# Moving the low-part split of the first two experts' GELU outputs from GpSimd to VectorE in the final MoE-only iteration

A Trainium2 kernel in raw Bass, reviewed for correctness before it was run.

## The reference

~~~python
import numpy as np
import jax
import jax.numpy as jnp
def _softmax(x, axis=-1):
    return jax.nn.softmax(x, axis=axis)
def _gelu(x):
    return jax.nn.gelu(x, approximate=True)
def _silu(x):
    return jax.nn.silu(x)
def _sigmoid(x):
    return jax.nn.sigmoid(x)
def _layernorm(x, axis=-1, eps=1e-5):
    m = jnp.mean(x, axis=axis, keepdims=True)
    v = jnp.var(x, axis=axis, keepdims=True)
    return (x - m) / jnp.sqrt(v + eps)
def _scatter_add(tgt, idx, src, axis=0):
    return tgt.at[idx].add(src)
def _segment_sum(src, seg, n):
    return jax.ops.segment_sum(src, seg, n)
kernel_name = 'mk_adj_ffn_d1_adj_256_28a5c7'
def setup_inputs(seed: int = 0):
    np.random.seed(seed)
    _w = jnp.asarray
    def _rec_inputs():
        import jax
        import jax.numpy as jnp
        _gk = jax.random.key(seed)
        x = -0.0002928 + 1 * jax.random.normal(jax.random.fold_in(_gk, 1), (128, 128, 256), jnp.float32)
        _w = (1.0 + jnp.arange(128, dtype=jnp.float32)) ** -0.5
        _w = _w / _w.mean()
        _pij = jnp.clip(0.03125 * _w[:, None] * _w[None, :], 0.0, 1.0)
        _a = jax.random.uniform(jax.random.fold_in(_gk, 2), (128, 128, 128)) < _pij
        _a = jnp.logical_or(_a, jnp.swapaxes(_a, -1, -2))
        _a = jnp.logical_or(_a, jnp.eye(128, dtype=bool))
        _af = _a.astype(jnp.float32)
        _af = _af * jax.random.uniform(jax.random.fold_in(_gk, 3), (128, 128, 128), jnp.float32, 0.05, 1)
        adj = _af
        return x, adj
    x, adj = _rec_inputs()
    def _L0_gnn_setup():
        import jax, jax.numpy as jnp
        import numpy as np
        B, N, D, H = (8, 2048, 256, 1024)
        RMS_EPS = 1e-06
        def _rmsnorm(h, w, eps=RMS_EPS):
            var = jnp.mean(jnp.square(h), axis=-1, keepdims=True)
            return h * jax.lax.rsqrt(var + eps) * w
        key = jax.random.key(seed)
        ks = jax.random.split(key, 5)
        x = jax.random.normal(ks[0], (B, N, D), dtype=jnp.float32)
        adjacency = jax.random.uniform(ks[1], (B, N, N), dtype=jnp.float32)
        epsilon = jnp.zeros((), dtype=jnp.float32)
        W1 = jax.random.normal(ks[2], (D, H), dtype=jnp.float32) * (1.0 / np.sqrt(D))
        b1 = jnp.zeros((H,), dtype=jnp.float32)
        rms_weight = jnp.ones((H,), dtype=jnp.float32)
        W2 = jax.random.normal(ks[3], (H, D), dtype=jnp.float32) * (1.0 / np.sqrt(H))
        b2 = jnp.zeros((D,), dtype=jnp.float32)
        return {'x': x, 'adjacency': adjacency, 'epsilon': epsilon, 'W1': W1, 'b1': b1, 'rms_weight': rms_weight, 'W2': W2, 'b2': b2}
    _L0_gnn_all = _L0_gnn_setup()
    _L0_gnn_in = {k: v for k, v in _L0_gnn_all.items() if k in ('epsilon', 'W1', 'b1', 'rms_weight', 'W2', 'b2', )}
    del _L0_gnn_all
    def _L0_ffn_setup():
        import jax, jax.numpy as jnp
        import numpy as np
        NUM_EXPERTS = 8
        TOP_K = 2
        B, S, D = (8, 8192, 256)
        def _moe(tokens, router_w, w1, b1, w2, b2):
            N = tokens.shape[0]
            E = router_w.shape[0]
            logits = tokens.astype(jnp.float32) @ router_w.astype(jnp.float32).T
            probs = jax.nn.softmax(logits, axis=-1)
            rw, re = jax.lax.top_k(probs, TOP_K)
            if TOP_K > 1:
                rw = rw / jnp.maximum(rw.sum(-1, keepdims=True), 1e-12)
            rw = rw.astype(tokens.dtype)
            combine = jnp.zeros((N, E), tokens.dtype).at[jnp.arange(N)[:, None], re].set(rw)
            out = tokens
            for e in range(E):
                h = jax.nn.gelu(tokens @ w1[e] + b1[e], approximate=False)
                y = h @ w2[e] + b2[e]
                out = out + combine[:, e:e + 1] * y
            return out
        key = jax.random.key(seed)
        ks = jax.random.split(key, 4)
        scale = 1.0 / np.sqrt(D).astype(np.float32)
        return {'input_embeddings': jax.random.normal(ks[0], (B, S, D), jnp.float32), 'router_w': jax.random.normal(ks[1], (NUM_EXPERTS, D), jnp.float32) * scale, 'w1': jax.random.normal(ks[2], (NUM_EXPERTS, D, D), jnp.float32) * scale, 'b1': jnp.zeros((NUM_EXPERTS, D), jnp.float32), 'w2': jax.random.normal(ks[3], (NUM_EXPERTS, D, D), jnp.float32) * scale, 'b2': jnp.zeros((NUM_EXPERTS, D), jnp.float32)}
    _L0_ffn_all = _L0_ffn_setup()
    _L0_ffn_in = {k: v for k, v in _L0_ffn_all.items() if k in ('router_w', 'w1', 'b1', 'w2', 'b2', )}
    del _L0_ffn_all
    return {
        "x": x,
        "adj": adj,
        "L0_gnn_epsilon": _L0_gnn_in["epsilon"],
        "L0_gnn_W1": _L0_gnn_in["W1"],
        "L0_gnn_b1": _L0_gnn_in["b1"],
        "L0_gnn_rms_weight": _L0_gnn_in["rms_weight"],
        "L0_gnn_W2": _L0_gnn_in["W2"],
        "L0_gnn_b2": _L0_gnn_in["b2"],
        "L0_ffn_router_w": _L0_ffn_in["router_w"],
        "L0_ffn_w1": _L0_ffn_in["w1"],
        "L0_ffn_b1": _L0_ffn_in["b1"],
        "L0_ffn_w2": _L0_ffn_in["w2"],
        "L0_ffn_b2": _L0_ffn_in["b2"],
    }
def reference(x, adj, L0_gnn_epsilon, L0_gnn_W1, L0_gnn_b1, L0_gnn_rms_weight, L0_gnn_W2, L0_gnn_b2, L0_ffn_router_w, L0_ffn_w1, L0_ffn_b1, L0_ffn_w2, L0_ffn_b2):
    import jax
    import jax.numpy as jnp
    def _L0_gnn_ref(x, adjacency, epsilon, W1, b1, rms_weight, W2, b2):
        import jax, jax.numpy as jnp
        import numpy as np
        B, N, D, H = (8, 2048, 256, 1024)
        RMS_EPS = 1e-06
        def _rmsnorm(h, w, eps=RMS_EPS):
            var = jnp.mean(jnp.square(h), axis=-1, keepdims=True)
            return h * jax.lax.rsqrt(var + eps) * w
        neighbor_sum = jnp.einsum('bnm,bmd->bnd', adjacency, x)
        agg = epsilon * x + neighbor_sum
        h = jnp.einsum('bnd,dh->bnh', agg, W1) + b1
        h = jax.nn.silu(_rmsnorm(h, rms_weight))
        out = jnp.einsum('bnh,hd->bnd', h, W2) + b2
        return out
    def _L0_ffn_ref(input_embeddings, router_w, w1, b1, w2, b2):
        import jax, jax.numpy as jnp
        import numpy as np
        NUM_EXPERTS = 8
        TOP_K = 2
        B, S, D = (8, 8192, 256)
        def _moe(tokens, router_w, w1, b1, w2, b2):
            N = tokens.shape[0]
            E = router_w.shape[0]
            logits = tokens.astype(jnp.float32) @ router_w.astype(jnp.float32).T
            probs = jax.nn.softmax(logits, axis=-1)
            rw, re = jax.lax.top_k(probs, TOP_K)
            if TOP_K > 1:
                rw = rw / jnp.maximum(rw.sum(-1, keepdims=True), 1e-12)
            rw = rw.astype(tokens.dtype)
            combine = jnp.zeros((N, E), tokens.dtype).at[jnp.arange(N)[:, None], re].set(rw)
            out = tokens
            for e in range(E):
                h = jax.nn.gelu(tokens @ w1[e] + b1[e], approximate=False)
                y = h @ w2[e] + b2[e]
                out = out + combine[:, e:e + 1] * y
            return out
        b, s, d = input_embeddings.shape
        tokens = input_embeddings.reshape(b * s, d)
        return _moe(tokens, router_w, w1, b1, w2, b2).reshape(b, s, d)
    x = x + _L0_gnn_ref(_layernorm(x, axis=-1), adj, L0_gnn_epsilon, L0_gnn_W1, L0_gnn_b1, L0_gnn_rms_weight, L0_gnn_W2, L0_gnn_b2)
    x = x + _L0_ffn_ref(_layernorm(x, axis=-1), L0_ffn_router_w, L0_ffn_w1, L0_ffn_b1, L0_ffn_w2, L0_ffn_b2)
    return x
_drawn_inputs = setup_inputs
def setup_inputs(seed=0):
    import zlib
    import numpy as np
    out = dict(_drawn_inputs(seed))
    spreads = {'L0_gnn_b1': (0.0, 0.1),
     'L0_gnn_rms_weight': (1.0, 0.2),
     'L0_gnn_b2': (0.0, 0.1),
     'L0_ffn_b1': (0.0, 0.356),
     'L0_ffn_b2': (0.0, 0.1)}
    factors = {}
    for name, (base, spread) in spreads.items():
        noise = np.random.default_rng([zlib.crc32(name.encode()), seed]).standard_normal(out[name].shape)
        drawn = base * np.exp(spread * noise) if base else spread * noise
        out[name] = jnp.asarray(drawn.astype(out[name].dtype))
    for name, factor in factors.items():
        out[name] = (out[name] * factor).astype(out[name].dtype)
    return out
~~~

## The kernel before

This version passed the check below.

Parts that the change does not touch are left out, as marked.

~~~python
from contextlib import ExitStack
import concourse.bass as bass
from concourse import mybir
F32 = mybir.dt.float32
F32R = mybir.dt.float32r
U32 = mybir.dt.uint32
ALU = mybir.AluOpType
ACT = mybir.ActivationFunctionType
AX_X = mybir.AxisListType.X
P = 128
LN_EPS = 1e-5
RMS_EPS = 1e-6
def _events(NJ, NE, NT):
    ev = {}
    ev["bank"] = ([("logits", "moe")] + [(f"h{j}", "gnn") for j in range(NJ)]
                  + [("adjT", "next"), ("ss", "gnn"), ("rms", "gnn"),
                     ("combT", "moe"), ("b2_0", "moe"), ("b2_1", "moe"), ("agg00", "next"), ("agg01", "next"),
                     ("agg10", "next"), ("agg11", "next"), ("xT0", "gnn"), ("xT1", "gnn")])
    ev["hidden"] = [(f"{e}_{f}", "moe") for e in range(NE) for f in range(2)]
    ev["expert"] = [(f"{e}_{y}", "moe") for e in range(NE) for y in range(2)]
    ev["w2"] = [(f"{j}", "gnn") for j in range(NJ)]
    ev["gelu"] = [(f"{e}_{f}", "moe") for e in range(NE) for f in range(2)]
    ev["gelu_hi"] = [(f"{e}_{f}", "moe") for e in range(NE) for f in range(2)]
    ev["h_even"] = [(f"{j}", "gnn") for j in range(0, NJ, 2)]
    ev["sq"] = [(f"{j}", "gnn") for j in range(NJ)]
# ... lines 26 to 50 left out
    ev["pow"] = [("exp0", "moe"), ("a", "next"), ("exp1", "moe"), ("rms", "gnn"), ("b", "gnn")]
    ev["gelu_lo"] = [(f"{e}_{f}", "moe") for e in range(NE) for f in range(2)]
    ev["sumsq"] = [(f"{j}", "gnn") for j in range(1, NJ)]
    ev["xb"] = [("x", "next")]
    ev["acc0"] = [("xn2", "gnn")]
    return ev
def gnn_moe_kernel(nc, x, adj, eps, W1, b1, rms_w, W2, b2, router_w, w1, eb1, w2, eb2, out):
    NB, N, D = x.shape
    H = W1.shape[1]
    NE = router_w.shape[0]
    GB = 4
    T = GB * N
    NG = NB // GB
    NT = T // P
    KC = D // P
    NA = 3
    NJ = H // P
    assert (N, D, T, KC) == (P, 256, 512, 2)
    EV = _events(NJ, NE, NT)
    H_SEM = ["h_even", "h_odd"]
    def parts(i):
        return [n for n, on in (("next", -1 <= i < NG - 1), ("gnn", 0 <= i < NG), ("moe", 1 <= i <= NG)) if on]
    def count(sem, what, i):
        names = [n for n, _ in EV[sem]]
        where = names.index(what)
        part = EV[sem][where][1]
        if part not in parts(i):
            assert i < 2
            return 0
# ... lines 80 to 83 left out
    class Step:
        def __init__(self, n, k=None):
            self.n, self.k = n, k
        def back(self, d):
            return Step(self.n - d, self.k)
        def at(self, f):
# ... lines 90 to 93 left out
            return f(self.n) + self.k * slope
        def has(self, part):
            return part in parts(self.n)
    with ExitStack() as ctx:
        def sb(name, shape, dt=F32):
            return ctx.enter_context(nc.sbuf_tensor(name, shape, dt))
# ... lines 100 to 110 left out
        ROWS = 2 * NJ + 2 * KC * NE
# ... lines 112 to 137 left out
        xT_hi, xT_lo = sb("xT_hi", [P, KC, T], F32R), sb("xT_lo", [P, KC, T], F32R)
        gelu = sb("gelu", [P, 2, T])
        gelu_hi, gelu_lo = sb("gelu_hi", [P, 2, KC, T], F32R), sb("gelu_lo", [P, 2, KC, T], F32R)
        stats = sb("stats", [P, 2, NT, 6])
        mean_var = sb("mean_var", [P, 2, NT, 2])
# ... lines 143 to 163 left out
        def bank(name):
            return ctx.enter_context(nc.psum_tensor(name, [P, 512], F32))
        A = [bank("A0"), bank("A1")]
        O = [bank("O0"), bank("O1")]
        HB = [bank("H0"), bank("H1")]
        Y = [bank("Y0"), bank("Y1")]
        BANK_OF = {"logits": 0, **{f"h{j}": (j + 1) % 2 for j in range(NJ)}, "ss": 1, "combT": 0,
                   "adjT": 0, "rms": 1, "b2_0": 0, "b2_1": 0, **{f"agg{c}{g}": g for c in range(2) for g in range(2)}, "xT0": 0, "xT1": 1}
        S = {name: ctx.enter_context(nc.semaphore(f"s_{name}")) for name in EV}
        s_x = [ctx.enter_context(nc.semaphore(f"s_x{p}")) for p in range(2)]
        s_adj = ctx.enter_context(nc.semaphore("s_adj_in"))
        s_out = [ctx.enter_context(nc.semaphore(f"s_out{p}")) for p in range(2)]
        s_small = ctx.enter_context(nc.semaphore("s_small"))
        s_const = ctx.enter_context(nc.semaphore("s_const"))
        s_stage = [ctx.enter_context(nc.semaphore(f"s_stage{p}")) for p in range(2 + NE)]
        s_whi = ctx.enter_context(nc.semaphore("s_whi"))
        s_wlo = [ctx.enter_context(nc.semaphore(f"s_wlo{n}")) for n in range(2 + NE)]
        s_eps = ctx.enter_context(nc.semaphore("s_eps"))
        s_passed = ctx.enter_context(nc.semaphore("s_passed"))
        s_wr = ctx.enter_context(nc.semaphore("s_wr"))
        s_turned = ctx.enter_context(nc.semaphore("s_turned"))
        s_cols = ctx.enter_context(nc.semaphore("s_cols"))
        s_ones = ctx.enter_context(nc.semaphore("s_ones"))
        s_eb2 = ctx.enter_context(nc.semaphore("s_eb2"))
        s_halfw = ctx.enter_context(nc.semaphore("s_halfw"))
        def wait(eng, sem, what, it):
            v = it.at(lambda i: count(sem, what, i))
            if it.k is None and v <= 0:
                return
            assert it.k is not None or v > 0
            assert count(sem, what, it.n) > 0, (sem, what, it.n)
            eng.wait_ge(S[sem], v)
        def wait_alone(eng, sem, what, it):
            wait(eng, sem, what, it)
            eng.sem_inc(s_passed, 1)
        def loaded(eng, sem, it, g, per=2):
            eng.wait_ge(sem, it.at(lambda i: 16 * (g(i) // per + 1)))
        SMALL = 16 * 9
        CONST = 8
        def iterations(eng, body, first=-1):
            for i in range(first, 2):
                body(Step(i))
            with eng.Fori(0, (NG - 4) // 2) as k:
                body(Step(2, k))
                body(Step(3, k))
            for i in range(NG - 2, NG + 1):
                body(Step(i))
        gelu_stage = gelu[:, :, :].rearrange("p f t -> p (f t)")
        acc_stage = acc[:, 1, :, :].rearrange("p t d -> p (t d)")
        STAGES = [
            (h[:, 0:NJ // 2, :].rearrange("p j t -> p (j t)"), W1.rearrange("(k p) h -> p k h", p=P),
             W1_hi[:, :, :].rearrange("p k h -> p (k h)"), W1_lo[:, :, :].rearrange("p k h -> p (k h)")),
            (h[:, NJ // 2:NJ, :].rearrange("p j t -> p (j t)"), W2.rearrange("(j p) d -> p j d", p=P),
             W2_hi[:, :, :].rearrange("p j d -> p (j d)"), W2_lo[:, :, :].rearrange("p j d -> p (j d)")),
        ]
        for w, hi, lo in ((w1, w1_hi, w1_lo), (w2, w2_hi, w2_lo)):
            for e in range(0, NE, 2):
                STAGES.append(([gelu_stage, acc_stage][(e // 2) % 2],
                               w[e:e + 2].rearrange("e (k p) f -> p (e k) f", p=P),
                               hi[:, e:e + 2, :, :].rearrange("p e k f -> p (e k f)"),
                               lo[:, e:e + 2, :, :].rearrange("p e k f -> p (e k f)")))
        LOW_BY_VECTOR = (0, 4, 5)
        def split_high(act, n):
            src, _, hi, _ = STAGES[n]
            act.wait_ge(s_stage[n], 16)
            act.activation(hi, src, ACT.Copy).then_inc(s_whi, 1)
        def split_low(eng, n):
            assert (eng is nc.vector) == (n in LOW_BY_VECTOR)
            src, _, hi, lo = STAGES[n]
            eng.wait_ge(s_whi, n + 1)
            eng.tensor_tensor(lo, src, hi.bitcast(F32), ALU.subtract).then_inc(s_wlo[n], 1)
        block = ctx.enter_context(nc.Block())
        @block.sync
        def _(sp):
            def load_x(it, g, p):
                sp.dma_start(x_in[:, p, :, :], x[bass.ds(g * GB, GB), :, :].rearrange("b n d -> n b d")).then_inc(s_x[p], 16)
            def load_adj(it, g):
                sp.dma_start(adj_in[:, :, :], adj[bass.ds(g * GB, GB), :, :].rearrange("b n m -> n b m")).then_inc(s_adj, 16)
            def store(it, g, p):
                wait(sp, "acc", f"{NE - 1}_1", it)
                sp.dma_start(out[bass.ds(g * GB, GB), :, :].rearrange("b n d -> n b d"), acc[:, p, :, :]).then_inc(s_out[p], 16)
            def stage(n):
# ... lines 246 to 257 left out
            load_adj(None, 1)
            for n in range(4, len(STAGES)):
                stage(n)
            def body(it, g, p):
                wait(sp, "adj_lo", "adjT", it)
                load_adj(it, g)
                wait(sp, "x2", "1", it)
                load_x(it, g, p)
                if it.has("moe"):
                    store(it, g - 3, 1 - p)
            body(Step(0), 2, 0)
            body(Step(1), 3, 1)
            with sp.Fori(0, (NG - 4) // 2) as k:
                body(Step(2, k), k * 2 + 4, 0)
                body(Step(3, k), k * 2 + 5, 1)
            for i in range(NG - 2, NG + 1):
                store(Step(i), i - 1, (i - 1) % 2)
            sp.wait_ge(s_out[0], 16 * (NG // 2))
            sp.wait_ge(s_out[1], 16 * (NG // 2))
        @block.gpsimd
        def _(pool):
            pool.memset(ident[:, :], 0.0).then_inc(s_const, 1)
            pool.memset(ones_stage, 1.0).then_inc(s_const, 1)
            pool.memset(neg_half[:, :], -0.5).then_inc(s_const, 1)
            pool.memset(e_base[:, :, :], 2.718281828459045).then_inc(s_const, 1)
            pool.iota(expert_no[:, :], [[1, NE]], base=0, channel_multiplier=0,
                      allow_small_or_imprecise_dtypes=True).then_inc(s_const, 1)
            pool.memset(low_row[:, :], 1.0).then_inc(s_const, 1)
            pool.wait_ge(s_const, 6)
            pool.affine_select(out=low_row[:, :], in_=low_row[:, :], compare_op=ALU.is_ge, fill=0.0, base=-2 * NE,
                               pattern=[[0, 1]], channel_multiplier=1).then_inc(s_const, 1)
            pool.affine_select(out=ident[:, :], in_=ident[:, :], compare_op=ALU.not_equal, fill=1.0, base=0,
                               pattern=[[-1, P]], channel_multiplier=1).then_inc(s_const, 1)
            pool.wait_ge(s_const, CONST)
            def body(it):
                prev = it.back(1)
                moe, gnn, nxt = it.has("moe"), it.has("gnn"), it.has("next")
                p = it.n % 2
                def gelu_low(e):
                    for f in range(2):
                        wait(pool, "gelu_hi", f"{e}_{f}", it)
                        if e >= 2:
                            wait(pool, "expert", f"{e - 2}_1", it)
                        elif prev.has("moe"):
                            wait(pool, "expert", f"{NE + e - 2}_1", prev)
                        pool.tensor_tensor(gelu_lo[:, e % 2, f, :], gelu[:, f, :], gelu_hi[:, e % 2, f, :].bitcast(F32),
                                           ALU.subtract).then_inc(S["gelu_lo"], 1)
                def add_square(j):
                    wait(pool, "sq", f"{j}", it)
                    if j == 1:
                        if prev.has("gnn"):
                            wait(pool, "bank", "rms", prev)
                        else:
                            pool.wait_ge(s_ones, 1)
                        pool.tensor_tensor(sumsq[:, :], sq[:, 0, :], sq[:, 1, :], ALU.add).then_inc(S["sumsq"], 1)
                    elif j > 1:
                        wait(pool, "sumsq", f"{j - 1}", it)
                        pool.tensor_tensor(sumsq[:, :], sumsq[:, :], sq[:, j % 2, :], ALU.add).then_inc(S["sumsq"], 1)
                def exponentials(half):
                    if half == 0:
                        wait(pool, "router", "shift", it)
                    ts = slice(2 * half, 2 * half + 2)
                    pool.tensor_tensor(expd[:, ts, :], e_base[:, ts, :], shifted[:, ts, :], ALU.pow).then_inc(S["pow"], 1)
                if moe:
                    exponentials(0)
                if nxt:
                    wait(pool, "ln", "a_var", it)
                    pool.tensor_tensor(rstd[:, 0, :], var_eps[:, 0, :], neg_half[:, :], ALU.pow).then_inc(S["pow"], 1)
                if moe:
                    gelu_low(0)
                    exponentials(1)
                if gnn:
                    add_square(1)
                if moe:
                    gelu_low(1)
                if gnn:
                    for j in range(2, NJ):
                        add_square(j)
                if moe:
                    gelu_low(2)
                if gnn:
                    wait(pool, "rms", "ms", it)
                    pool.tensor_tensor(rrms[:, :], ms_eps[:, :], neg_half[:, :], ALU.pow).then_inc(S["pow"], 1)
                if moe:
                    for e in range(3, 6):
                        gelu_low(e)
                if nxt:
                    wait(pool, "ln", f"a_x{NT - 1}", it)
                    if it.n == -1:
                        pool.wait_ge(s_small, SMALL)
                    pool.tensor_tensor(x_in[:, 1 - p, :, :], x_in[:, 1 - p, :, :],
                                       b2_row[:, :].unsqueeze(1).broadcast_to([P, GB, D]), ALU.add).then_inc(S["xb"], 1)
                if it.n == 0:
                    for n in range(6, 2 + NE):
                        split_low(pool, n)
                if moe:
                    gelu_low(6)
                if gnn:
                    wait(pool, "ln", "b_var", it)
                    pool.tensor_tensor(rstd[:, 1, :], var_eps[:, 1, :], neg_half[:, :], ALU.pow).then_inc(S["pow"], 1)
                if moe:
                    gelu_low(7)
                if gnn:
                    wait(pool, "ln", f"b_x{NT - 1}", it)
                    pool.tensor_tensor(acc[:, p, :, :], acc[:, p, :, :], xn[:, :, :], ALU.add).then_inc(S["acc0"], 1)
            body(Step(-1))
            for n in range(1, 4):
                split_low(pool, n)
            iterations(pool, body, 0)
        @block.scalar
        def _(act):
            act.dma_start(eps_col[:, :], eps.partition_broadcast(P)).then_inc(s_eps, 16)
            act.dma_start(rows[0:NJ], b1.rearrange("(j p) -> j p", p=P)).then_inc(s_small, 16)
            act.dma_start(rows[NJ:2 * NJ], rms_w.rearrange("(j p) -> j p", p=P)).then_inc(s_small, 16)
            r0 = 2 * NJ
            act.dma_start(rows[r0:r0 + KC * NE], eb1.rearrange("e (k p) -> (e k) p", p=P)).then_inc(s_small, 16)
            for kc in range(KC):
                r0 = 2 * NJ + KC * NE + kc * NE
                act.dma_start(rows[r0:r0 + NE], router_w[:, kc * P:(kc + 1) * P]).then_inc(s_small, 16)
            for s in range(3):
                act.dma_start(sq[s * NE:(s + 1) * NE, 1, 0:D], eb2).then_inc(s_small, 16)
            act.dma_start(b2_row[:, :], b2.partition_broadcast(P)).then_inc(s_small, 16)
            def body(it):
                prev = it.back(1)
                moe, gnn, nxt = it.has("moe"), it.has("gnn"), it.has("next")
                def gelu_row(e, f):
                    wait(act, "hidden", f"{e}_{f}", it)
                    if e >= 1:
                        wait(act, "gelu_lo", f"{e - 1}_{f}", it)
                    elif prev.has("moe"):
                        wait(act, "gelu_lo", f"{NE - 1}_{f}", prev)
                    act.activation(gelu[:, f, :], HB[f][:, :], ACT.Gelu,
                                   bias=eb1_col[:, e, f:f + 1]).then_inc(S["gelu"], 1)
                def high_row(e, f):
                    wait(act, "gelu", f"{e}_{f}", it)
                    if e >= 2:
                        wait(act, "expert", f"{e - 2}_1", it)
                    elif prev.has("moe"):
                        wait(act, "expert", f"{NE + e - 2}_1", prev)
                    act.activation(gelu_hi[:, e % 2, f, :], gelu[:, f, :], ACT.Copy).then_inc(S["gelu_hi"], 1)
                apart = (0, 1, 2, 4, 5) if gnn else ()
                def gelus(e):
                    for f in range(2):
                        gelu_row(e, f)
                        if e not in apart:
                            high_row(e, f)
                def gelu_high(e):
# ... lines 405 to 407 left out
                def hidden_rows(j):
                    wait(act, "bank", f"h{j}", it)
                    if prev.has("gnn"):
                        wait(act, "act_lo", f"{j}", prev)
                    if j < KC:
                        wait(act, "lo", f"agg{j}", prev)
                    elif it.n == 0:
                        act.wait_ge(s_wlo[2 * j // NJ], 1)
                    act.activation(h[:, j, :], A[BANK_OF[f"h{j}"]][:, :], ACT.Identity,
                                   bias=b1_col[:, j:j + 1]).then_inc(S["h_even"], 1)
                def squares(a, b):
                    for j in range(a, b):
                        wait(act, H_SEM[j % 2], f"{j}", it)
                        if j == 2:
                            wait(act, "sumsq", "1", it)
                        elif j > 2:
                            wait(act, "sumsq", f"{j - 2}", it)
                        elif prev.has("gnn"):
                            wait(act, "silu", f"{NJ - 2 + j}", prev)
                        act.activation(sq[:, j % 2, :], h[:, j, :], ACT.Square).then_inc(S["sq"], 1)
# ... lines 428 to 435 left out
                def silu_high(a, b):
                    for j in range(a, b):
                        wait(act, "silu", f"{j}", it)
                        if j >= NA:
                            wait(act, "w2", f"{j - NA}", it)
                        elif prev.has("gnn"):
                            wait(act, "w2", f"{NJ - 1}", prev)
                        act.activation(act_hi[:, j % NA, :], h[:, j, :], ACT.Copy).then_inc(S["act_hi"], 1)
# ... lines 444 to 454 left out
                if moe:
                    gelu_high(0)
                if gnn and not moe:
                    squares(0, 2)
                    hidden_rows(2)
# ... lines 460 to 463 left out
                    squares(6, 8)
                if gnn and moe:
                    hidden_rows(2)
                    squares(0, 2)
                if moe:
                    gelus(1)
                if gnn and moe:
                    hidden_rows(4)
                    squares(2, 3)
                if moe:
                    gelu_high(1)
                if gnn and moe:
                    hidden_rows(6)
                    squares(3, 4)
                if it.n == -1:
                    adjacency_high()
                if nxt:
                    wait(act, "ln", f"a_x{NT - 1}", it)
                    if prev.has("next"):
                        wait(act, "bank", "agg11", prev)
                    act.activation(xn_hi[:, :, :], xn[:, :, :], ACT.Copy).then_inc(S["hi"], 1)
                stages(-1, 0)
                if gnn and moe:
                    squares(4, 7)
                if moe:
                    gelus(2)
                if gnn and moe:
                    squares(7, 8)
                if moe:
                    gelu_high(2)
                if nxt and it.n != -1:
                    adjacency_high()
                stages(-1, 1)
# ... lines 497 to 543 left out
        def _(dve):
            dve.wait_ge(s_const, CONST)
            dve.tensor_copy(ones[:, :], ones_stage).then_inc(s_ones, 1)
            def body(it):
                prev = it.back(1)
                moe, gnn, nxt = it.has("moe"), it.has("gnn"), it.has("next")
                p = it.n % 2
                q = 1 - p
# ... lines 552 to 560 left out
                def norm_apply(which, part, src):
                    wait(dve, "pow", which, it)
                    for t in range(NT):
                        dve.tensor_scalar(xn[:, t, :], src[:, t, :], mean_var[:, part, t, 0:1], rstd[:, part, t:t + 1],
                                          ALU.subtract, ALU.mult).then_inc(S["ln"], 1)
                def router_shift():
                    wait(dve, "bank", "logits", it)
# ... lines 568 to 572 left out
                    wait(dve, "router", "max", it)
                    if prev.has("moe"):
                        wait(dve, "pow", "exp1", prev)
                    dve.tensor_tensor(shifted[:, :, :], logit, top_logit[:, :].unsqueeze(2).broadcast_to([P, NT, NE]),
                                      ALU.subtract).then_inc(S["router"], 1)
                def router_top():
                    wait(dve, "pow", "exp1", it)
# ... lines 580 to 593 left out
                def router_combine():
# ... lines 595 to 609 left out
                    wait(dve, "router", "c1", it)
                    if prev.has("moe"):
                        wait(dve, "bank", "combT", prev)
                        wait(dve, "acc", f"{NE - 1}_1", prev)
                    dve.tensor_tensor(comb[:, :, :], mask[:, 0, :, :], mask[:, 1, :, :], ALU.add).then_inc(S["router"], 1)
                    wait(dve, "router", "comb", it)
                    dve.tensor_copy(comb_stack[:, :, 0:NE], comb[:, :, :]).then_inc(S["router"], 1)
                    wait(dve, "router", "hi", it)
                    dve.tensor_tensor(comb_stack[:, :, NE:2 * NE], comb[:, :, :], comb_stack[:, :, 0:NE].bitcast(F32),
                                      ALU.subtract).then_inc(S["router"], 1)
                    dve.tensor_copy(comb_stack[:, :, 2 * NE:3 * NE], comb_stack[:, :, 0:NE].bitcast(F32)).then_inc(S["router"], 1)
                def expert_sum(e):
# ... lines 622 to 624 left out
                    else:
                        wait(dve, "acc", f"{e - 1}_1", it)
                    if e in (4, 5):
                        wait(dve, "b2", f"{e - 4}", it)
                    for y in range(2):
                        wait(dve, "expert", f"{e}_{y}", it)
                        for t in range(2):
                            tt = 2 * y + t
# ... lines 633 to 647 left out
                def silu_low(a, b):
                    for j in range(a, b):
                        wait(dve, "act_hi", f"{j}", it)
                        dve.tensor_tensor(act_lo[:, j % NA, :], h[:, j, :], act_hi[:, j % NA, :].bitcast(F32),
                                          ALU.subtract).then_inc(S["act_lo"], 1)
                def add_b2(y):
                    wait(dve, "bank", f"b2_{y}", it)
                    wait(dve, "acc", f"{3 + y}_1", it)
                    a = acc[:, q, 2 * y:2 * y + 2, :].rearrange("p t d -> p (t d)")
                    dve.tensor_tensor(a, A[BANK_OF[f"b2_{y}"]][:, :], a, ALU.add).then_inc(S["b2"], 1)
                def aggregate_sum(c):
                    for g in range(2):
                        if c == 0 and g == 0:
                            if it.n == -1:
                                dve.wait_ge(s_wlo[0], 1)
                            elif gnn:
                                wait(dve, "act_lo", f"{NJ - 1}", it)
                        wait(dve, "bank", f"agg{c}{g}", it)
# ... lines 666 to 668 left out
                def aggregate_low(c):
                    wait(dve, "hi", f"agg{c}", it)
                    dve.tensor_tensor(agg_lo[:, c, :], agg[:, c, :], agg_hi[:, c, :].bitcast(F32), ALU.subtract).then_inc(S["lo"], 1)
                def low_of_bank(name, lo, hi):
                    wait(dve, "hi", name, it)
                    dve.tensor_tensor(lo, A[BANK_OF[name]][:, :], hi.bitcast(F32), ALU.subtract).then_inc(S["lo"], 1)
                def hidden_rows(j):
                    wait(dve, "bank", f"h{j}", it)
                    if prev.has("gnn"):
                        wait(dve, "act_lo", f"{j}", prev)
                    if j < KC:
                        wait(dve, "lo", f"agg{j}", prev)
                    elif it.n == 0:
                        dve.wait_ge(s_wlo[2 * j // NJ], 1)
                    dve.tensor_scalar(h[:, j, :], A[BANK_OF[f"h{j}"]][:, :], b1_col[:, j:j + 1], None,
                                      ALU.add).then_inc(S["h_odd"], 1)
                def stages(i, *numbers):
                    if it.n == i:
                        for n in numbers:
                            split_low(dve, n)
                def adjacency_eps():
                    wait(dve, "bank", "adjT", it)
                    if it.n == -1:
                        dve.wait_ge(s_eps, 16)
                    dve.scalar_tensor_tensor(out=adj_in[:, :, :], in0=ident[:, :].unsqueeze(1).broadcast_to([P, GB, N]),
                                             scalar=eps_col[:, 0:1], in1=A[0][:, :].rearrange("p (b n) -> p b n", b=GB),
                                             op0=ALU.mult, op1=ALU.add).then_inc(S["adj"], 1)
                def adjacency_low():
                    wait(dve, "adj_hi", "adjT", it)
                    dve.tensor_tensor(adjT_split[:, :, 1, :], adj_in[:, :, :], adjT_split[:, :, 0, :].bitcast(F32),
                                      ALU.subtract).then_inc(S["adj_lo"], 1)
                if moe:
                    router_shift()
                if nxt:
                    loaded(dve, s_x[q], it, lambda i: i + 1)
                    norm_stats("a", 0, x_in[:, q])
                if gnn:
                    hidden_rows(1)
                if nxt:
                    if prev.has("gnn"):
                        wait(dve, "acc0", "xn2", prev)
                    elif prev.has("next"):
                        wait(dve, "lo", "xn", prev)
                    if it.n == -1:
                        adjacency_eps()
                    norm_apply("a", 0, x_in[:, q])
                    if it.n == -1:
                        adjacency_low()
                if gnn:
                    hidden_rows(3)
                if moe:
                    router_top()
                if gnn:
                    hidden_rows(5)
                if moe:
                    router_combine()
                if gnn:
                    hidden_rows(7)
                if moe:
                    expert_sum(0)
                if nxt:
                    wait(dve, "hi", "xn", it)
                    dve.tensor_tensor(xn_lo[:, :, :], xn[:, :, :], xn_hi[:, :, :].bitcast(F32), ALU.subtract).then_inc(S["lo"], 1)
                if nxt and it.n != -1:
                    adjacency_eps()
                if moe:
                    expert_sum(1)
                if nxt and it.n != -1:
                    adjacency_low()
                stages(-1, 0)
                if gnn:
                    wait(dve, "bank", "ss", it)
                    dve.tensor_scalar(ms_eps[:, :], A[1][:, 0:NT], 1.0 / H, RMS_EPS, ALU.mult, ALU.add).then_inc(S["rms"], 1)
                stages(0, 4)
                if gnn:
                    wait(dve, "pow", "rms", it)
                    dve.tensor_copy(rrms_hi[:, :], rrms[:, :]).then_inc(S["rms"], 1)
                    wait(dve, "rms", "hi", it)
                    dve.tensor_tensor(rrms_lo[:, :], rrms[:, :], rrms_hi[:, :].bitcast(F32), ALU.subtract).then_inc(S["rms"], 1)
                    for diag, part, dep in ((diag_hi, rrms_hi[:, :].bitcast(F32), "hi"), (diag_lo, rrms_lo[:, :], "lo")):
                        wait(dve, "rms", dep, it)
                        dve.tensor_tensor(diag.rearrange("p (t n) -> p t n", t=NT), ident[:, :].unsqueeze(1).broadcast_to([P, NT, P]),
                                          part.unsqueeze(2).broadcast_to([P, NT, P]), ALU.mult).then_inc(S["rms"], 1)
                stages(0, 5)
                if moe:
                    expert_sum(2)
                if gnn:
                    y_row(0)
                    y_row(1)
# ... lines 758 to 827 left out
            dve.wait_ge(s_wr, 1)
            dve.tensor_tensor(wr_split[:, :, 1, :], wr, wr_split[:, :, 0, :].bitcast(F32), ALU.subtract).then_inc(s_wr, 1)
            dve.tensor_copy(eb2_stack[:, :], eb2_sb).then_inc(s_eb2, 1)
            dve.wait_ge(s_eb2, 1)
            dve.tensor_tensor(eb2_sb, eb2_sb, eb2_stack[:, :].bitcast(F32), ALU.subtract).then_inc(s_eb2, 1)
            dve.wait_ge(s_eb2, 2)
            dve.tensor_scalar(eb2_sb, eb2_sb, low_row[:, 0:1], None, ALU.mult).then_inc(s_eb2, 1)
            dve.tensor_scalar(high_row[:, :], low_row[:, :], 1.0, -1.0, ALU.subtract, ALU.mult).then_inc(s_eb2, 1)
            dve.wait_ge(s_eb2, 4)
            dve.scalar_tensor_tensor(out=eb2_stack[:, :], in0=eb2_stack[:, :].bitcast(F32), scalar=high_row[:, 0:1],
# ... lines 838 to 842 left out
        def _(pe):
# ... lines 844 to 848 left out
            def body(it):
                prev = it.back(1)
                moe, gnn, nxt = it.has("moe"), it.has("gnn"), it.has("next")
                def expert_hidden(e, fs=(0, 1)):
                    for f in fs:
                        if e >= 1:
                            wait(pe, "gelu", f"{e - 1}_{f}", it)
                        elif prev.has("moe"):
                            wait(pe, "gelu", f"{NE - 1}_{f}", prev)
                        if e == 0 and f == 0:
                            wait(pe, "lo", "xT1", prev)
                        for c in range(KC):
# ... lines 861 to 864 left out
                def expert_out(e):
                    for f in range(2):
                        wait(pe, "gelu_lo", f"{e}_{f}", it)
                    for y in range(2):
                        if e >= 1:
                            wait(pe, "acc", f"{e - 1}_{y}", it)
                        elif prev.has("moe"):
                            wait(pe, "acc", f"{NE - 1}_{y}", prev)
                        for t in range(2):
                            ts = slice((2 * y + t) * P, (2 * y + t + 1) * P)
                            for f in range(2):
                                mm = three(Y[y][:, t * D:(t + 1) * D], gelu_hi[:, e % 2, f, ts], gelu_lo[:, e % 2, f, ts],
                                           w2_hi[:, e, f, :], w2_lo[:, e, f, :], f == 0, f == 1)
                        mm.then_inc(S["expert"], 1)
                def hidden_rows(j):
                    if j == 0:
                        wait(pe, "lo", "xT1", prev)
                        wait(pe, "lo", "agg1", prev)
                        if it.n == 0:
                            pe.wait_ge(s_wlo[0], 1)
                    elif j == 1:
                        if moe:
                            wait(pe, "router", "copy", it)
# ... lines 888 to 918 left out
                def comb_transposed():
                    wait(pe, "router", "hi2", it)
                    if nxt:
                        wait(pe, "adj", "epsI", it)
                    elif gnn:
                        wait(pe, "h_odd", f"{NJ - 1}", it)
                    else:
# ... lines 926 to 951 left out
                def project(j):
                    wait(pe, "act_lo", f"{j}", it)
                    if j == 0:
                        if prev.has("gnn"):
                            wait(pe, "x2", "1", prev)
                        if it.n == 0:
                            pe.wait_ge(s_wlo[1], 1)
                    for y in range(2):
                        for t in range(2):
                            ts = slice((2 * y + t) * P, (2 * y + t + 1) * P)
                            mm = three(O[y][:, t * D:(t + 1) * D], act_hi[:, j % NA, ts], act_lo[:, j % NA, ts],
                                       W2_hi[:, j, :], W2_lo[:, j, :], j == 0 and t == 0, j == NJ - 1)
                    mm.then_inc(S["w2"], 1)
                def aggregate(c):
# ... lines 966 to 968 left out
                    for g in range(2):
                        if c == 1:
                            wait(pe, "agg_sum", f"0{g}", it)
                        elif g == 0 and moe:
                            wait(pe, "b2", "1", it)
                        elif g == 1 and gnn:
                            wait(pe, "y", f"{NJ - 1}", it)
                        for i in range(2):
# ... lines 977 to 983 left out
                def tokens_transposed():
                    for c in range(KC):
                        if nxt:
                            wait(pe, "agg_sum", f"1{c}", it)
                        elif c == 0:
                            if moe:
                                wait(pe, "b2", "1", it)
# ... lines 991 to 1067 left out
_INS = ['x', 'adj', 'L0_gnn_epsilon', 'L0_gnn_W1', 'L0_gnn_b1', 'L0_gnn_rms_weight', 'L0_gnn_W2', 'L0_gnn_b2',
        'L0_ffn_router_w', 'L0_ffn_w1', 'L0_ffn_b1', 'L0_ffn_w2', 'L0_ffn_b2']
_OUTS = [((128, 128, 256), 'float32')]
def kernel(**inputs):
# ... lines 1072 to 1077 left out
    for name in _INS:
# ... lines 1079 to 1082 left out
        args.append(nc.dram_tensor(f"in_{name}_dram", a.shape, _mybir.dt.from_np(a.dtype), kind="ExternalInput").ap())
    for i, (shape, dtype) in enumerate(_OUTS):
        dt = _mybir.dt.from_np(_np.dtype(dtype))
        args.append(nc.dram_tensor(f"out_{i}_dram", shape, dt, kind="ExternalOutput").ap())
# ... lines 1087 to 1091 left out
~~~

## The change

The last iteration (`it.n == NG`) has only the MoE part, so VectorE no longer has GNN work ahead of the router, while GpSimd is the slower engine for the two-input subtract. The change lifts `gelu_low` into a helper that takes the engine. When `moe and not gnn`, VectorE computes the low halves of experts 0 and 1 between `router_shift` and `router_top`. GpSimd still does experts 2 to 7 there and all eight experts in every other iteration. The waits, the buffers and the `gelu_lo` event numbering stay the same, so consumers need no edit.

~~~diff
--- before.py
+++ after.py
@@ -199,8 +199,18 @@
         def loaded(eng, sem, it, g, per=2):
             eng.wait_ge(sem, it.at(lambda i: 16 * (g(i) // per + 1)))
         SMALL = 16 * 9
         CONST = 8
+        def gelu_low(eng, it, e):
+            prev = it.back(1)
+            for f in range(2):
+                wait(eng, "gelu_hi", f"{e}_{f}", it)
+                if e >= 2:
+                    wait(eng, "expert", f"{e - 2}_1", it)
+                elif prev.has("moe"):
+                    wait(eng, "expert", f"{NE + e - 2}_1", prev)
+                eng.tensor_tensor(gelu_lo[:, e % 2, f, :], gelu[:, f, :], gelu_hi[:, e % 2, f, :].bitcast(F32),
+                                  ALU.subtract).then_inc(S["gelu_lo"], 1)
         def iterations(eng, body, first=-1):
             for i in range(first, 2):
                 body(Step(i))
             with eng.Fori(0, (NG - 4) // 2) as k:
@@ -292,17 +302,8 @@
             def body(it):
                 prev = it.back(1)
                 moe, gnn, nxt = it.has("moe"), it.has("gnn"), it.has("next")
                 p = it.n % 2
-                def gelu_low(e):
-                    for f in range(2):
-                        wait(pool, "gelu_hi", f"{e}_{f}", it)
-                        if e >= 2:
-                            wait(pool, "expert", f"{e - 2}_1", it)
-                        elif prev.has("moe"):
-                            wait(pool, "expert", f"{NE + e - 2}_1", prev)
-                        pool.tensor_tensor(gelu_lo[:, e % 2, f, :], gelu[:, f, :], gelu_hi[:, e % 2, f, :].bitcast(F32),
-                                           ALU.subtract).then_inc(S["gelu_lo"], 1)
                 def add_square(j):
                     wait(pool, "sq", f"{j}", it)
                     if j == 1:
                         if prev.has("gnn"):
@@ -322,26 +323,27 @@
                     exponentials(0)
                 if nxt:
                     wait(pool, "ln", "a_var", it)
                     pool.tensor_tensor(rstd[:, 0, :], var_eps[:, 0, :], neg_half[:, :], ALU.pow).then_inc(S["pow"], 1)
-                if moe:
-                    gelu_low(0)
+                if moe and gnn:
+                    gelu_low(pool, it, 0)
+                if moe:
                     exponentials(1)
                 if gnn:
                     add_square(1)
-                if moe:
-                    gelu_low(1)
+                if moe and gnn:
+                    gelu_low(pool, it, 1)
                 if gnn:
                     for j in range(2, NJ):
                         add_square(j)
                 if moe:
-                    gelu_low(2)
+                    gelu_low(pool, it, 2)
                 if gnn:
                     wait(pool, "rms", "ms", it)
                     pool.tensor_tensor(rrms[:, :], ms_eps[:, :], neg_half[:, :], ALU.pow).then_inc(S["pow"], 1)
                 if moe:
                     for e in range(3, 6):
-                        gelu_low(e)
+                        gelu_low(pool, it, e)
                 if nxt:
                     wait(pool, "ln", f"a_x{NT - 1}", it)
                     if it.n == -1:
                         pool.wait_ge(s_small, SMALL)
@@ -350,14 +352,14 @@
                 if it.n == 0:
                     for n in range(6, 2 + NE):
                         split_low(pool, n)
                 if moe:
-                    gelu_low(6)
+                    gelu_low(pool, it, 6)
                 if gnn:
                     wait(pool, "ln", "b_var", it)
                     pool.tensor_tensor(rstd[:, 1, :], var_eps[:, 1, :], neg_half[:, :], ALU.pow).then_inc(S["pow"], 1)
                 if moe:
-                    gelu_low(7)
+                    gelu_low(pool, it, 7)
                 if gnn:
                     wait(pool, "ln", f"b_x{NT - 1}", it)
                     pool.tensor_tensor(acc[:, p, :, :], acc[:, p, :, :], xn[:, :, :], ALU.add).then_inc(S["acc0"], 1)
             body(Step(-1))
@@ -715,8 +717,11 @@
                     if it.n == -1:
                         adjacency_low()
                 if gnn:
                     hidden_rows(3)
+                if moe and not gnn:
+                    gelu_low(dve, it, 0)
+                    gelu_low(dve, it, 1)
                 if moe:
                     router_top()
                 if gnn:
                     hidden_rows(5)
~~~

## The check

The check is the build for the chip, then a run in the instruction-level simulator with its race detector on. The run must end, and the outputs must be finite and agree with the reference within bounds. The ways it can end:

A. it passes
B. a data race: two accesses to the same memory (SBUF, PSUM or DRAM) that nothing orders, a PSUM bank conflict among them
C. a semaphore race: a wait that different increments can meet, or an increment or clear that is not ordered with a wait and can change what the wait sees
D. deadlock or hang: instructions wait on each other for ever, whether the build finds the cycle, the simulator stops, or the run times out
E. NaN or inf turns up in an output or on the way
F. wrong values: finite, but they differ from the reference by more than the check allows
G. a read of memory that was never written or still holds another tile's data, or an access out of bounds
H. the build refuses the kernel: no space, an operand or instruction that the hardware rules do not allow, or a check of the builder such as low-precision accumulation
I. the chip stops the program with an error

## The review, before the run

**Scope.** NB = 128 and GB = 4 give NG = 32. `moe and not gnn` holds only for `it.n == 32`, a static trip outside both `Fori` loops. `moe and gnn` on GpSimd is the exact complement, so each of the 16 splits is done once.

**Counts.** `gelu_lo` has 16 events per MoE iteration, so it stands at 16 × 31 = 496 when iteration 32 starts. VectorE then adds 0_0 → 497, 0_1 → 498, 1_0 → 499 and 1_1 → 500. GpSimd continues with 2_0 → 501, up to 512. The totals match `count`. These numbers name events only if the increments land in that order, and two engines now raise one semaphore.

**Handover GpSimd → VectorE (496 → 497): ordered.** VectorE's `expert_sum(7)` of iteration 31 waits on `expert` 7_1. PE posts that only after `wait(pe, "gelu_lo", f"{e}_{f}", it)` for 7_0 and 7_1. VectorE program order does the rest.

**Handover VectorE → GpSimd (500 → 501): least trusted.** `gelu_low(pool, it, 2)` with f = 0 waits for `gelu_hi` 2_0 and `expert` 0_1. Tracing both back:
- `gelu_hi` 2_0 follows `gelu_row(2, 0)` on ScalarE. That row waits for `hidden` 2_0 and `wait(act, "gelu_lo", f"{e - 1}_{f}", it)`, which is 1_0, or 499. It does not wait for 1_1.
- `expert` 0_1 follows `expert_out(0)`, which waits for `gelu_lo` only up to 0_1, or 498.
- `hidden` 2_0 waits for `gelu` 1_0.
- GpSimd's own earlier work is `exponentials(0)` and `exponentials(1)`. It waits only for `router` "shift", which precedes the new VectorE code.

None of these includes VectorE's 1_1. With `apart = ()`, ScalarE runs `high_row(1, 1)` and then `gelu_row(2, 0)`, while VectorE's 1_1 subtract starts from that same `gelu_hi` 1_1. The two chains run side by side.

Next, `gelu_row(2, 1)` waits for `gelu_lo` ≥ 500, meaning 1_1. If GpSimd's 2_0 lands before VectorE's 1_1, it brings the count from 499 to 500 and satisfies that wait. ScalarE could then overwrite `gelu[:, 1, :]` while VectorE reads it. PE's wait for 1_1 in `expert_out(1)` has the same ambiguity. Likely timing favours VectorE, but timing is not an order. The Trainium skill's architecture overview states that engines run in parallel and synchronise only through semaphores.

**Could hidden PE order close it?** Only if PE waits for VectorE's later work, or for 1_1 itself, before `expert_hidden(2)`.
- `comb_transposed` does not help. In full iterations ScalarE runs `gelus(2)` before `squares(7, 8)`, so `hidden` 2 must precede `ss`, which precedes `combT` in the bank list.
- `expert_out(1)` ahead of `expert_hidden(2)` would help. The two-slot `gelu_hi`/`gelu_lo` with waits on expert `e - 2` suggests the opposite, pipelined order.

Elsewhere each visible event semaphore has one raising engine: `h_even`/`h_odd` are split by engine, and `s_wlo` is one per stage. This change departs from that.

**Checked and safe:**
- `gelu_lo` slots: VectorE's 0 and 1 wait for `expert` 6_1 and 7_1 of the previous trip, so PE has finished reading.
- `gelu` reuse for expert 1: `gelu_row(1, f)` waits for 0_f, when VectorE is the only raiser.
- Deadlock: `gelu_low(dve, it, 1)` needs `gelu_hi` 1_1, which needs PE `hidden` 1 and VectorE's own 0_f. `hidden` 1 also precedes `ss`, so it does not wait for `combT`. `router_top` waits for `pow` exp1, and GpSimd reaches that without expert 0 or 1.
- Operands: same shapes and bitcast, SBUF only, all from partition 0. VectorE already does the same subtraction for `act_lo` and `xn_lo`.
- Numerics: the same fp32 subtract; no new uninitialised read.

Chances: A 17%, B 6%, C 70%, D 3%, E 0.5%, F 1.5%, G 0.5%, H 1%, I 0.5%.

Forecast: C.

## The result

The version failed with a semaphore race.

~~~text
SemaphoreRace: Pool (I-804) increments semaphore 127:s_gelu_lo from 500 to 501 and is not ordered after PE (I-7548)'s wait for it >= 500, which can be met by DVE (I-4037) (incremented it to 500) and also by this update: on hardware the wait may pass after either.
~~~

## The repair

A later version passed the same check. Against the failing version:

~~~diff
--- before.py
+++ after.py
@@ -330,18 +330,20 @@
                     exponentials(1)
                 if gnn:
                     add_square(1)
                 if moe and gnn:
                     gelu_low(pool, it, 1)
                 if gnn:
                     for j in range(2, NJ):
                         add_square(j)
                 if moe:
+                    if not gnn:
+                        wait(pool, "gelu_hi", "2_1", it)
                     gelu_low(pool, it, 2)
                 if gnn:
                     wait(pool, "rms", "ms", it)
                     pool.tensor_tensor(rrms[:, :], ms_eps[:, :], neg_half[:, :], ALU.pow).then_inc(S["pow"], 1)
                 if moe:
                     for e in range(3, 6):
                         gelu_low(pool, it, e)
                 if nxt:
                     wait(pool, "ln", f"a_x{NT - 1}", it)
~~~

## Why

**The fault.** Two engines raise `S["gelu_lo"]` in the last MoE trip, and nothing fixes the order at one handover between them. The added lines are:

`if moe and not gnn:`
`gelu_low(dve, it, 0)`
`gelu_low(dve, it, 1)`

together with GpSimd's next call, `gelu_low(pool, it, 2)`.

**The arithmetic.** A MoE trip holds 16 `gelu_lo` events, 8 experts times 2. MoE runs for `it.n` = 1 to 32, so the count is 31 × 16 = 496 when trip 32 begins. VectorE's four subtracts take it to 497 (0_0), 498 (0_1), 499 (1_0) and 500 (1_1). GpSimd's 2_0 takes it to 501. The message shows these values: DVE "incremented it to 500" and Pool goes "from 500 to 501". PE's wait for 500 is `wait(pe, "gelu_lo", f"{e}_{f}", it)` with e = 1, f = 1.

**What GpSimd waits for.** Before 2_0 it waits for `gelu_hi` 2_0 and `expert` 0_1.
- `gelu_hi` 2_0 comes after ScalarE's `gelu_row(2, 0)`, whose `gelu_lo` wait is for 1_0, value 499.
- `expert` 0_1 comes after PE's waits for 0_0 and 0_1, values 497 and 498.

Neither chain contains VectorE's 1_1.

So this order is allowed:
1. VectorE finishes 1_0; the count is 499.
2. GpSimd's 2_0 finishes first; the count is 500.
3. PE's wait for 500 passes while VectorE is still writing `gelu_lo[:, 1, 1, :]`.

In the reported run the updates came in the intended order. The tool objects because the wait "may pass after either".

PE's order of calls is in lines left out, but the message settles the part that matters. `gelu_hi` 2_0 depends on PE's `hidden` 2_0. Had `expert_hidden(2)` stood after that wait for 500, GpSimd's update would have been ordered behind it.

**The repair.** In the trip without GNN, GpSimd first does `wait(pool, "gelu_hi", "2_1", it)`. There `apart` is empty, so `gelus(2)` on ScalarE runs `gelu_row(2, 0)`, `high_row(2, 0)`, `gelu_row(2, 1)`, `high_row(2, 1)`. `gelu_row(2, 1)` waits for `gelu_lo` 1_1, value 500, before `high_row(2, 1)` raises `gelu_hi` 2_1. While GpSimd is held, only VectorE can supply 497 to 500. Hence GpSimd's 501 always follows VectorE's 500.

Any wait for 500 now means that 1_1 has landed. That covers PE's wait in the message and ScalarE's wait in `gelu_row(2, 1)`, which guards the reuse of `gelu[:, 1, :]`. This is a cure: it adds a real order and hides nothing from the checker. Waiting for `gelu_hi` 2_0 alone is what the failing version already did, and that event lies ahead of the wait for 500.

**No cycle.** `gelu_hi` 2_1 needs `hidden` 2_1, `gelu_lo` 1_1 from VectorE, and `expert` 0_1, which needs expert 0's low parts and the previous trip's `acc` events, both from VectorE. None needs GpSimd's expert 2, and the repaired version passed. The price is that GpSimd starts 2_0 only after 2_1's high part.

**Unrelated lines.** Lifting `gelu_low` into a helper keeps the waits. The `moe and gnn` guards take from GpSimd the four increments that VectorE adds, so the count of increments is unchanged. The `if not gnn` in the repair only limits the wait to the one trip with two raising engines.

**Not settled.** The evidence does not show whether the bad order ever occurs in time, or how large the output error would be. A separate semaphore for VectorE's four events, with the consumers' waits and the numbering changed to match, should also remove the ambiguity; not run.

## On a chip

Yes in principle: if GpSimd's 2_0 landed before VectorE's 1_1, PE could read old or half-written `gelu_lo[:, 1, 1, :]`, and ScalarE could overwrite `gelu[:, 1, :]` under VectorE's read, giving wrong values without an error. This rests on the code and on the Trainium skill's architecture overview, which says that engines run in parallel and synchronise only through semaphores. No hardware run is shown, and since ScalarE must do further expert 2 work before GpSimd can start, VectorE would probably win the race most of the time.

## The review in hindsight

The forecast was right. The deciding step was to number the events (500 for 1_1, 501 for 2_0), trace both of GpSimd's waits back, and conclude "None of these includes VectorE's 1_1." The tool reports the same pair of updates.

The review built its scenario on ScalarE's wait in `gelu_row(2, 1)` and gave PE's wait one sentence: "PE's wait for 1_1 in `expert_out(1)` has the same ambiguity." PE's wait is the one the tool named. Both come from the same missing order, so this is a matter of emphasis.

The question it left open, whether "`expert_out(1)` ahead of `expert_hidden(2)`" closes the gap, depends on PE's call order, which is in lines left out. Its inference from the two-slot buffers was the right one.

Its finding that the earlier handover, 496 to 497, is ordered agrees with the repaired version passing without any change there.

## What to carry to other kernels

When part of a sequence of events moves to another engine but keeps its semaphore, number the increments and check each handover: where a wait can be met by either engine's increment, order the new engine's first increment after the old engine's last. Here program order gave that order for free while GpSimd alone raised the semaphore; a correct total does not replace it. One repair is to hold the second engine on an event that already lies behind a wait for the first engine's last value. Check that, while it is held, nothing but the first engine can bring the semaphore to that value, and that this event needs nothing from the second engine's held work.
